# A change to a kernel

A Trainium2 kernel in Tile for eight cores. Each change is traced through the code before it is run; then its result is given, and at the end why.

## The inputs

From the reference program:

~~~python
kernel_name = 'mk_vit_tower_d1_tok_img256_r4_616a53'
~~~

The reference program's inputs, by name, type and shape, before any split over the cores:

~~~text
x: bfloat16 [32, 64, 64, 1]
L0_tok_p_w: bfloat16 [32, 3]
L0_tok_p_b: bfloat16 [32]
L0_tok_fw: bfloat16 [4, 2, 32, 32, 12, 12, 2]
L0_tok_w1_w: bfloat16 [4, 32, 32]
L0_tok_w1_b: bfloat16 [4, 32]
L0_tok_w2_w: bfloat16 [4, 32, 32]
L0_tok_w2_b: bfloat16 [4, 32]
L0_tok_q1_w: bfloat16 [4, 32]
L0_tok_q1_b: bfloat16 [4]
L0_tok_q2_w: bfloat16 [1, 4]
L0_tok_q2_b: bfloat16 [1]
L0_attn_Wq: bfloat16 [64, 512]
L0_attn_bq: bfloat16 [512]
L0_attn_Wk: bfloat16 [64, 512]
L0_attn_bk: bfloat16 [512]
L0_attn_Wv: bfloat16 [64, 512]
L0_attn_bv: bfloat16 [512]
L0_attn_Wu: bfloat16 [512, 64]
L0_attn_bu: bfloat16 [64]
L0_ffn_Wq_pk: bfloat16 [64, 512]
L0_ffn_pk_keys: bfloat16 [2, 64, 8, 32]
L0_ffn_Wq: bfloat16 [64, 512]
L0_ffn_keys_table: bfloat16 [32768, 64]
L0_ffn_values_table: bfloat16 [32768, 64]
L0_ffn_Wo: bfloat16 [512, 64]
~~~

## The kernel

This version passes the check below. Parts that the changes do not touch are left out, as marked.

~~~python
import numpy as np
import concourse.bass as bass
from concourse import mybir
F = mybir.ActivationFunctionType
OP = mybir.AluOpType
AX = mybir.AxisListType
BF = mybir.dt.bfloat16
HF = mybir.dt.float16
FP = mybir.dt.float32
def input_shard_spec():
    return {"x": (("core_a", "core_b", "hbm"), None, None, None)}
def V(t, p0, pn, off, dims):
    b = t[p0:p0 + pn]
    return bass.AP(b.tensor, b.offset + off, [list(b.ap[0])] + [list(d) for d in dims])
def _dft():
    n = np.arange(64)
    th = 2 * np.pi / 64
    kx = np.r_[0:12, 52:64]
    ky = np.arange(12)
    cyy, syy = np.cos(th * np.outer(n, ky)) / 8, np.sin(th * np.outer(n, ky)) / 8
    cxx, sxx = np.cos(th * np.outer(n, kx)) / 8, np.sin(th * np.outer(n, kx)) / 8
    wy = np.where(ky == 0, 1.0, 2.0)
    FY = np.zeros((2, 64, 2, 12, 2))
# ... lines 24 to 26 left out
    FY = FY.reshape(128, 48)
    IX = np.zeros((12, 2, 2, 2, 2, 2, 64))
    for h in range(2):
        for b in range(2):
            C, S = cxx[:, h * 12:h * 12 + 12].T, sxx[:, h * 12:h * 12 + 12].T
# ... lines 32 to 35 left out
    IX = np.concatenate([IX.reshape(96, 256), np.zeros((1, 256))])
    IX[96, :128] = 0.125
    IY = np.zeros((2, 16, 4, 2, 4, 32))
    FN = np.zeros((4, 32, 2, 4, 12, 2))
# ... lines 40 to 45 left out
    IY = IY.reshape(128, 256)
    FN = FN.reshape(128, 192)
    FX = np.zeros((2, 64, 2, 2, 12, 2, 2))
    for h in range(2):
        for b in range(2):
            C, S = cxx[:, h * 12:h * 12 + 12], sxx[:, h * 12:h * 12 + 12]
# ... lines 52 to 55 left out
    FX = FX.reshape(128, 192)
    lin = np.linspace(0.0, 1.0, 64).astype(np.float32).astype(np.float64)
    gx = np.broadcast_to(lin[:, None], (64, 64))
    gy = gx.T
    CG = np.zeros((4, 32, 2, 3, 12, 2, 2))
# ... lines 61 to 68 left out
    CG = CG.reshape(128, 288)
    I128 = np.eye(128)
    D32 = np.tile(np.eye(32), (4, 1))
    SO = np.zeros((32, 4, 4, 32))
    for o in range(4):
        SO[:, o, o] = 1.0
    SO = SO.reshape(128, 128)
    LG = np.repeat(np.eye(32), 4, axis=0)
    return dict(FY=FY, IX=IX, IY=IY, FX=FX, CG=CG, I128=I128, D32=D32, FN=FN, SO=SO, LG=LG)
def _pack16():
    d = _dft()
    cols, off, o = [], {}, 0
    for k in ("I128", "FY", "FX", "CG", "IX", "IY", "FN", "D32", "SO", "LG"):
        m = np.zeros((128, d[k].shape[1]), np.float16)
        m[:d[k].shape[0]] = d[k].astype(np.float16)
        off[k] = o
        o += m.shape[1]
        cols.append(m)
    return np.ascontiguousarray(np.concatenate(cols, 1)), off
def _pack32():
    lin = np.linspace(0.0, 1.0, 64).astype(np.float32)
    i = np.tile(np.arange(64), 2)
    m = np.zeros((128, 128 + 64 + 2), np.float32)
    m[:, :128] = np.eye(128)
    m[:, 128:192] = lin[None]
    m[:, 192] = lin[i]
    m[:, 193] = (i > 0)
    return m
def _packb():
    i = np.tile(np.arange(64), 2)[:, None]
    j = np.arange(64)[None]
    m = np.zeros((128, 256), np.float32)
    m[:, :64] = np.where(j >= i, -1e30, 0.0)
    m[:, 64:128] = np.where(j <= i, 0.0, -1e30)
    m[:, 128:] = np.eye(128)
    return m
def kernel(tc, ins, outs):
    _body(tc, ins, outs, None)
def _body(tc, ins, outs, dbg):
    from contextlib import ExitStack
    nc = tc.nc
    out = outs[0]
    PSUM = bass.MemoryType.PSUM
    p16, O16 = _pack16()
    c16_d = nc.inline_tensor(p16, name="c16")
    c32_d = nc.inline_tensor(_pack32(), name="c32")
    cb_d = nc.inline_tensor(_packb(), name="cbf")
    mm = nc.tensor.matmul
    def tap(name, ap):
        if dbg is not None and name in dbg:
            nc.gpsimd.dma_start(out=dbg[name], in_=ap)
    EG = mybir.EngineType
    def after(eng):
        for i in reversed(nc.cur_bb.bb.instructions):
            if i.engine == eng and "DMA" not in type(i).__name__:
                return tc.issue_after(i)
        raise RuntimeError("no instruction")
    flip = [0]
    def evac(out_, in_, eng=None):
        if eng is None:
            flip[0] ^= 1
            eng = "a" if flip[0] else "v"
        if eng == "a":
            nc.scalar.copy(out_, in_)
        elif eng == "v":
            nc.vector.tensor_copy(out_, in_)
        else:
            nc.gpsimd.tensor_copy(out_, in_)
    es = ExitStack()
    with es:
        cst = es.enter_context(tc.tile_pool(name="cst", bufs=1))
        tokes = es.enter_context(ExitStack())
        fwp = tokes.enter_context(tc.tile_pool(name="fwp", bufs=2))
        tk = tokes.enter_context(tc.tile_pool(name="tk", bufs=1))
        xs = cst.tile([128, 2, 64], BF, name="xs")
        c16 = cst.tile([128, p16.shape[1]], HF, name="c16t")
        c32 = cst.tile([128, 194], FP, name="c32t")
        cb = cst.tile([128, 256], BF, name="cbt")
        pcat = tk.tile([32, 32], BF, name="pcat")
        w1n = tk.tile([128, 32], BF, name="w1n")
        w2n = tk.tile([128, 32], BF, name="w2n")
        w2k = tk.tile([32, 4, 32], BF, name="w2k")
        q1T = tk.tile([32, 4], BF, name="q1T")
        b1r = tk.tile([128, 4, 32], BF, name="b1r")
        b2r = tk.tile([64, 4], BF, name="b2r")
        b2s = tk.tile([64, 4], FP, name="b2s")
        bsum = tk.tile([32, 5], BF, name="bsum")
        qbc = cst.tile([128, 9], BF, name="qbc")
        fws = []
        def load_fw(l, mid=None):
            t = fwp.tile([128, 9216], BF, name="fw", tag="fw")
            for h in range(2):
                src = ins["L0_tok_fw"][l, h].rearrange("i o x y c -> i (o x y c)")
                nc.sync.dma_start(out=t[64 * h:64 * h + 32, :], in_=src)
                if mid and h == 0:
                    mid()
                nc.sync.dma_start(out=t[64 * h + 32:64 * h + 64, 0:9215], in_=src[:, 1:9216])
            fws.append(t)
        nc.vector.memset(pcat[:], 0.0)
        nc.sync.dma_start(out=xs[:], in_=ins["x"][:, :, :, :].rearrange("(bp b2) x y c -> (b2 x) bp (y c)", bp=2))
        with nc.allow_non_contiguous_dma(reason="tiny"):
            nc.scalar.dma_start(out=pcat[:, 0:3], in_=ins["L0_tok_p_w"][:, :])
            nc.scalar.dma_start(out=pcat[:, 3:4], in_=ins["L0_tok_p_b"][:].rearrange("(p o) -> p o", o=1))
        def early():
            nc.sync.dma_start(out=c16[:], in_=c16_d[:, :])
            nc.sync.dma_start(out=w1n[:], in_=ins["L0_tok_w1_w"].rearrange("l o i -> (l o) i"))
            nc.sync.dma_start(out=w2n[:], in_=ins["L0_tok_w2_w"].rearrange("l o i -> (l o) i"))
        load_fw(0, early)
        nc.scalar.preload_act_table(F.Exp)
        with nc.allow_non_contiguous_dma(reason="tiny"):
            nc.gpsimd.dma_start(out=b1r[96:97, :, :], in_=ins["L0_tok_w1_b"].rearrange("(u l) o -> u l o", u=1))
# ... lines 180 to 191 left out
        load_fw(1)
        o_ = lambda k, w, p0=0, pn=128, e=0: c16[p0:p0 + pn, O16[k] + e:O16[k] + e + w]
        I16 = o_("I128", 128)
        I32 = c32[:, 0:128]
        Ib = cb[:, 128:256]
        wqkv = cst.tile([65, 3, 512], BF, name="wqkv")
        wu = cst.tile([128, 4, 64], BF, name="wu")
        bu = cst.tile([1, 64], BF, name="bu")
        wpk = cst.tile([64, 8, 2, 32], BF, name="wpk")
        wfq = cst.tile([64, 512], BF, name="wfq")
        wo = cst.tile([128, 4, 64], BF, name="wo")
        kn = cst.tile([64, 2, 256], BF, name="kn")
        def load_weights():
            for i, n in enumerate("qkv"):
                nc.sync.dma_start(out=wqkv[0:64, i, :], in_=ins["L0_attn_W" + n][:, :])
                nc.sync.dma_start(out=wqkv[64:65, i, :], in_=ins["L0_attn_b" + n][:].rearrange("(u e) -> u e", u=1))
            nc.sync.dma_start(out=wu[:], in_=ins["L0_attn_Wu"].rearrange("(k p) e -> p k e", p=128))
            nc.sync.dma_start(out=bu[:], in_=ins["L0_attn_bu"][:].rearrange("(u e) -> u e", u=1))
            for p in range(2):
                nc.sync.dma_start(out=wpk[:, :, p, :], in_=ins["L0_ffn_Wq_pk"][:, p * 256:p * 256 + 256].rearrange("e (h d) -> e h d", h=8))
            nc.sync.dma_start(out=wfq[:], in_=ins["L0_ffn_Wq"][:, :])
            nc.sync.dma_start(out=wo[:], in_=ins["L0_ffn_Wo"].rearrange("(k p) e -> p k e", p=128))
            nc.sync.dma_start(out=kn[:], in_=ins["L0_ffn_pk_keys"].rearrange("p k h d -> k p (h d)"))
        ones = cst.tile([1, 128], BF, name="ones")
        nc.gpsimd.memset(ones[:], 1.0)
        zt = cst.tile([128, 256], HF, name="zt")
        nc.gpsimd.memset(zt[:], 0.0)
        mhalf = cst.tile([128, 2], FP, name="mhalf")
        nc.gpsimd.memset(mhalf[:], -0.5)
        tabA = cst.tile([128, 6, 2, 32, 64], BF, name="tabA")
        K0X = cst.tile([128, 2, 32, 2, 64], BF, name="K0X")
        K0s = cst.tile([128, 2, 64], BF, name="K0s")
        K1X = cst.tile([128, 2, 4, 64], BF, name="K1X")
        KB = cst.tile([64, 8, 2, 64], BF, name="KB")
        KP = [cst.tile([128, 32, 128], BF, name="KP%d" % i) for i in range(3)]
        Q = [cst.tile([128, 256], HF, name="Q%d" % h) for h in range(8)]
        def load_tab(t, h, hs):
            for i, n in enumerate(("keys", "values")):
                for b in range(2):
                    src = ins["L0_ffn_%s_table" % n][h * 4096:(h + 1) * 4096, :].rearrange(
                        "(i b k) d -> b i (k d)", b=2, k=32)[b]
                    nc.sync.dma_start(out=V(t, 64 * b, 64, (hs * 2 + i) * 2048, [[1, 2048]]), in_=src)
        def load_kp(h):
            hg, hh = divmod(h, 4)
            kp = KP[h % len(KP)]
            nc.sync.dma_start(out=kp[0:32, :, :], in_=K0X[32 * hh:32 * hh + 32, hg].rearrange("p k b i -> p k (b i)"))
            nc.sync.dma_start(out=kp[32:64, :, :].rearrange("p (r a) i -> p r (a i)", r=16),
                              in_=V(K1X, 32 * hh, 32, hg * 256, [[0, 16], [1, 256]]))
        def prep_keys():
            nc.gpsimd.memset(KB[:], 0.0)
            for k in KP:
                nc.gpsimd.memset(k[64:128, :, :], -1.0)
            for h in range(8):
                nc.gpsimd.memset(Q[h][64:128, :], 0.0)
            for p in range(2):
                for hg in range(2):
                    ps = bank()
                    mm(ps[:, 0:64], lhsT=kn[:, p, hg * 128:hg * 128 + 128], rhs=I16[0:64, 0:64], start=True, stop=True)
                    if p == 0:
                        evac(K0s[:, hg], ps[:, 0:64], "v")
                        nc.gpsimd.tensor_copy(K0X[:, hg], V(K0s, 0, 128, hg * 64, [[1, 32], [32, 2], [0, 64]]))
                    else:
                        evac(K1X[:, hg], V(ps, 0, 128, 0, [[0, 4], [1, 64]]), "v")
            for h in range(8):
                hg, hh = divmod(h, 4)
                nc.sync.dma_start(out=KB[0:32, h, 0, :], in_=K0s[32 * hh:32 * hh + 32, hg])
                nc.sync.dma_start(out=KB[32:64, h, 1, :], in_=K1X[32 * hh:32 * hh + 32, hg, 0, :])
            for h in range(len(KP)):
                load_kp(h)
        H = tk.tile([128, 3, 12, 4, 2, 4, 2], HF, name="H")
        X1 = tk.tile([128, 2, 8, 16, 4], HF, name="X1")
        Y = tk.tile([128, 2, 2, 12, 32], HF, name="Y")
        nc.vector.memset(Y[:], 0.0)
        W1B = tk.tile([128, 4, 4, 32], BF, name="W1B")
        WE = tk.tile([128, 4, 32], BF, name="WE")
        WEN = tk.tile([128, 4, 32], BF, name="WEN")
        w2p = tk.tile([128, 4, 32], BF, name="w2p")
        w1p = tk.tile([128, 4, 32], BF, name="w1p")
        coef = tk.tile([128, 4, 8, 4], FP, name="coef")
        BASE = tk.tile([128, 2, 4, 64], FP, name="BASE")
        BS = tk.tile([128, 2, 2, 4, 64], HF, name="BS")
        pq = tokes.enter_context(tc.tile_pool(name="pq", bufs=1, space=PSUM))
        pp = tokes.enter_context(tc.tile_pool(name="pp", bufs=7, space=PSUM))
        bank = lambda: pp.tile([128, 512], FP, name="pb", tag="pb")
        ps = bank()
        xh = tk.tile([128, 128], HF, name="xh")
        nc.vector.tensor_copy(xh[:], xs[:].rearrange("p a b -> p (a b)"))
        mm(ps[:, 0:128], lhsT=xh[:], rhs=I16, start=True, stop=True)
        xT = tk.tile([128, 128], HF, name="xT")
        evac(xT[:], ps[:, 0:128], "a")
        ps = bank()
        mm(ps[:, 0:48], lhsT=xT[:], rhs=o_("FY", 48), start=True, stop=True)
        evac(Y[:, :, :, :, 0], ps[:, 0:48].rearrange("p (b k c) -> p b c k", b=2, k=12), "a")
        nc.vector.memset(H[:], 0.0)
        nc.vector.memset(W1B[:], 0.0)
        nc.vector.memset(X1[:], 0.0)
        ps = bank()
        pc4 = tk.tile([32, 4, 32], BF, name="pc4")
        nc.vector.tensor_copy(pc4[:], V(pcat, 0, 32, 0, [[0, 4], [1, 32]]))
        mm(ps[:, 0:32], lhsT=pc4[:].rearrange("p j i -> p (j i)"), rhs=I16[0:32, 0:32], start=True, stop=True)
        evac(WE[:, 3, :], ps[:, 0:32], "v")
        nc.vector.tensor_copy(w2p[:], V(w2n, 0, 128, 0, [[0, 4], [1, 32]]))
        nc.vector.tensor_copy(w1p[:], V(w1n, 0, 128, 0, [[0, 4], [1, 32]]))
        ps = bank()
        mm(ps[:, 0:128], lhsT=w2p[:].rearrange("p j i -> p (j i)"), rhs=I16, start=True, stop=True)
        evac(WE[:, 0:3, :], ps[:, 0:96].rearrange("p (l i) -> p l i", l=3), "v")
        nc.vector.tensor_scalar(WEN[:], WE[:], -1.0, None, op0=OP.mult)
        ps = bank()
# ... lines 300 to 302 left out
        def stepD(first):
            Z = tk.tile([128, 2, 3, 12, 4, 2], HF, name="Z", tag="Z", bufs=2)
# ... lines 305 to 343 left out
        Z = stepD(True)
        stepE(Z, 3, True)
        tap("H0", H[:])
        def qcoef():
            ps = bank()
            mm(ps[:, 0:4], lhsT=w2k[:].rearrange("o l i -> o (l i)"), rhs=q1T[:], start=True, stop=True)
            cc_ = tk.tile([128, 4], FP, name="cc_")
            evac(cc_[:], ps[:, 0:4], "v")
            ce = tk.tile([128, 32, 4], HF, name="ce")
            nc.vector.tensor_tensor(ce[:], V(c16, 0, 128, O16["LG"], [[1, 32], [0, 4]]), V(cc_, 0, 128, 0, [[0, 32], [1, 4]]), op=OP.mult)
            ps = bank()
            mm(ps[:, 0:128], lhsT=o_("SO", 128), rhs=ce[:].rearrange("p a m -> p (a m)"), start=True, stop=True)
            evac(coef[:], ps[:, 0:128].rearrange("p (l s m) -> p l s m", l=4, s=8), "v")
        qf = cst.tile([128, 9], FP, name="qf")
        def base():
            bs1 = tk.tile([32, 1], FP, name="bs1")
            nc.vector.tensor_reduce(bs1[:], bsum[:], axis=AX.X, op=OP.add)
            bs2 = tk.tile([32, 2], BF, name="bs2")
# ... lines 362 to 368 left out
            cA = tk.tile([128, 16], FP, name="cA")
# ... lines 370 to 372 left out
            cx = tk.tile([128, 4], FP, name="cx")
            nc.vector.scalar_tensor_tensor(cx[:], cA[:, 4:8], c32[:, 192:193], cA[:, 12:16], op0=OP.mult, op1=OP.add)
            for m in range(4):
                t = tk.tile([128, 64], FP, name="bt", tag="bt", bufs=2)
# ... lines 377 to 383 left out
        qacc = pq.tile([128, 2, 256], FP, name="qacc")
# ... lines 385 to 387 left out
        def qmm(l):
            for og in range(8):
                for bp in range(2):
                    for half in range(2):
                        mm(qacc[:, bp, half * 128:half * 128 + 128], lhsT=rrs[l][:, bp, half, og, :],
                           rhs=qrs[l][:, og].rearrange("p m y -> p (m y)"), start=False, stop=False)
        nc.gpsimd.tensor_scalar(b2s[:], b2r[:], 64.0, None, op0=OP.mult)
        for l in range(4):
            nc.gpsimd.tensor_scalar(V(X1, 96, 1, 0, [[512, 2], [64, 8], [1, 4]]), V(b1r, 96, 1, l * 32, [[0, 2], [4, 8], [1, 4]]),
                                    64.0, None, op0=OP.mult)
            QR = tk.tile([128, 8, 4, 32], HF, name="QR", tag="QR", bufs=2)
# ... lines 399 to 402 left out
            W = fws[l]
            G = tk.tile([128, 2, 36, 2, 4], HF, name="G", tag="G", bufs=2)
# ... lines 405 to 434 left out
            T = tk.tile([128, 2, 8, 128], HF, name="T", tag="T", bufs=1)
# ... lines 436 to 445 left out
            Rr = tk.tile([128, 2, 2, 8, 128], HF, name="R", tag="R", bufs=2)
# ... lines 447 to 460 left out
            if l < 3:
# ... lines 462 to 469 left out
                Z = stepD(False)
# ... lines 471 to 486 left out
        h0 = cst.tile([128, 2, 64], FP, name="h0")
        hm = cst.tile([128, 4, 2, 64], FP, name="hm")
        for bp in range(2):
# ... lines 490 to 497 left out
        def layernorm(src, nT):
            ag = sm.tile([128, 2, 2], FP, name="ag", tag="ag")
            for bp in range(2):
                st = sm.tile([128, 6], FP, name="st", tag="st")
                nc.vector.bn_stats(st[:], src[:, bp, :])
                nc.vector.bn_aggr(ag[:, bp, :], st[:])
            rs = sm.tile([128, 2], FP, name="rs", tag="rs")
            ve = sm.tile([128, 2], FP, name="ve", tag="ve")
            nc.vector.tensor_scalar(ve[:], ag[:, :, 1], 1e-5, None, op0=OP.add)
            nc.gpsimd.tensor_tensor(rs[:], ve[:], mhalf[:], op=OP.pow)
            for bp in range(2):
                nn = sm.tile([128, 64], HF, name="nn", tag="nn")
                nc.vector.tensor_scalar(nn[:], src[:, bp, :], ag[:, bp, 0:1], rs[:, bp:bp + 1], op0=OP.subtract, op1=OP.mult)
                ps = pm.tile([128, 512], FP, name="pm", tag="pm")
                mm(ps[0:64, 0:128], lhsT=nn[:], rhs=I16, start=True, stop=True)
                evac(nT[0:64, bp * 128:bp * 128 + 128], ps[0:64, 0:128], "av"[bp])
        h2 = cst.tile([128, 2, 64], FP, name="h2")
        with tc.tile_pool(name="sm", bufs=2) as sm, tc.tile_pool(name="at", bufs=1) as at, \
                tc.tile_pool(name="pm", bufs=4, space=PSUM) as pm, \
                tc.tile_pool(name="psc", bufs=2, space=PSUM) as psc:
            pbank = lambda: pm.tile([128, 512], FP, name="pm", tag="pm")
            nT = at.tile([65, 256], HF, name="nT")
            nc.gpsimd.memset(nT[64:65, :], 1.0)
            layernorm(h0, nT)
            qk = at.tile([128, 2, 4, 256], HF, name="qk")
# ... lines 523 to 532 left out
            vv = at.tile([128, 2, 512], HF, name="vv")
            sps = []
            for bp in range(2):
                sp = psc.tile([128, 2, 512], FP, name="sp", tag="sp")
# ... lines 537 to 546 left out
            for bp in range(2):
                for v in range(2):
                    mx = sm.tile([128, 4], FP, name="mx", tag="mx", bufs=4)
                    nc.vector.tensor_reduce(mx[:], sps[bp][:, v, 0:256].rearrange("p (h j) -> p h j", h=4), axis=AX.X, op=OP.max, negate=True)
                    eb = sm.tile([128, 4, 64], HF, name="eb", tag="eb", bufs=4)
# ... lines 552 to 558 left out
            for bp in range(2):
                for v in range(2):
                    eb = ebs[bp * 2 + v]
                    sv = sm.tile([128, 4], FP, name="sv", tag="sv", bufs=4)
                    nc.vector.tensor_reduce(sv[:], eb[:], axis=AX.X, op=OP.add)
                    rv = sm.tile([128, 4], FP, name="rv", tag="rv", bufs=4)
                    nc.vector.reciprocal(rv[:], sv[:])
                    pb = sm.tile([128, 4, 64], HF, name="pbt", tag="pbt", bufs=4)
                    nc.vector.scalar_tensor_tensor(pb[:], eb[:], c32[:, 193:194], V(rv, 0, 128, 0, [[1, 4], [0, 64]]), op0=OP.mult, op1=OP.mult)
                    tp = pbank()
                    for k in range(4):
                        for b2 in range(2):
                            r = 64 * b2
                            mm(tp[r:r + 64, k * 64:k * 64 + 64], lhsT=pb[r:r + 64, k, :], rhs=I16[r:r + 64, r:r + 64],
                               start=True, stop=True, tile_position=(r, r))
                    pt = sm.tile([128, 4, 64], HF, name="pt", tag="pt", bufs=4)
                    evac(pt[:].rearrange("p h i -> p (h i)"), tp[:, 0:256], "a")
                    pts[bp, v] = pt
            OT = at.tile([128, 4, 256], HF, name="OT")
            for bp in range(2):
                op_ = psc.tile([128, 2, 512], FP, name="sp", tag="sp")
                for v in range(2):
                    c = 64 * v
                    for k in range(4):
                        for b2 in range(2):
                            r = 64 * b2
                            mm(op_[c:c + 64, b2, k * 64:k * 64 + 64], lhsT=vv[r:r + 64, bp, (2 * k + v) * 64:(2 * k + v) * 64 + 64],
                               rhs=pts[bp, v][r:r + 64, k, :], start=True, stop=True, tile_position=(r, c))
                for b2 in range(2):
                    evac(OT[:, :, bp * 128 + b2 * 64:bp * 128 + b2 * 64 + 64], op_[:, b2, 0:256].rearrange("p (k t) -> p k t", k=4), "av"[b2])
                fp = pbank()
                mm(fp[:, 0:64], lhsT=ones[:], rhs=bu[:], start=True, stop=False)
                for k in range(4):
                    mm(fp[:, 0:64], lhsT=OT[:, k, bp * 128:bp * 128 + 128], rhs=wu[:, k, :], start=False, stop=(k == 3))
                nc.vector.tensor_tensor(h2[:, bp, :], fp[:, 0:64], h0[:, bp, :], op=OP.add)
            for b in range(2):
                tap("h2%d" % b, h2[:, b, :])
        res = cst.tile([128, 2, 64], BF, name="res")
        with tc.tile_pool(name="sm2", bufs=2) as sm, tc.tile_pool(name="ff", bufs=1) as ff, \
                tc.tile_pool(name="pu", bufs=4, space=PSUM) as pu, tc.tile_pool(name="pk", bufs=1, space=PSUM) as pk, \
                tc.tile_pool(name="pm3", bufs=2, space=PSUM) as pm, tc.tile_pool(name="pt3", bufs=1, space=PSUM) as ptk:
            abank = lambda: pm.tile([128, 512], FP, name="pm", tag="pm")
            tbank = lambda: ptk.tile([128, 512], FP, name="pt", tag="pt")
            n2T = ff.tile([64, 256], HF, name="n2T")
            q2 = ff.tile([64, 8, 256], HF, name="q2")
            tabB = ff.tile([128, 2, 2, 32, 64], BF, name="tabB")
            for h in range(2):
                load_tab(tabB, 6 + h, h)
            rz = [ff.tile([128, 2], FP, name="rz%d" % h) for h in range(8)]
            C2 = [ff.tile([128, 2, 2], HF, name="C2%d" % h) for h in range(8)]
            OT = [ff.tile([128, 256], HF, name="OT2%d" % k) for k in range(4)]
            ORD = {EG.PE, EG.Activation, EG.DVE, EG.Pool}
            RECT = [(0, 1, 16), (1, 1, 8), (2, 2, 5), (4, 4, 3), (8, 8, 1)]
            def qproj(h):
                ps = pu.tile([128, 512], FP, name="up", tag="up")
                for u in range(2):
                    mm(ps[0:64, u * 256:u * 256 + 256], lhsT=wpk[:, h + u].rearrange("e p d -> e (p d)"), rhs=n2T[:], start=True, stop=True)
                for u in range(2):
                    evac(Q[h + u][0:64, :], ps[0:64, u * 256:u * 256 + 256], "av"[u])
            def q2proj(h):
                for v in range(0, 4, 2):
                    ps = pu.tile([128, 512], FP, name="up", tag="up")
                    for u in range(2):
                        mm(ps[0:64, u * 256:u * 256 + 256], lhsT=wfq[:, (h + v + u) * 64:(h + v + u) * 64 + 64], rhs=n2T[:], start=True, stop=True)
                    nc.scalar.mul(q2[0:64, h + v:h + v + 2, :].rearrange("p a b -> p (a b)"), ps[0:64, :], 0.125)
            def topk(h, eng, d1=4, d2=5):
                ps = tbank()
                for bp in range(2):
                    mm(ps[:, bp * 128:bp * 128 + 128], lhsT=Q[h][0:64, bp * 128:bp * 128 + 128],
                       rhs=KB[:, h].rearrange("p a b -> p (a b)"), start=True, stop=True)
                yield 1
                A = sm.tile([128, 2, 2, 16], FP, name="A", tag="A")
                for w in range(2):
                    ss = [ps[:, w * 128 + p * 64:w * 128 + p * 64 + 64] for p in range(2)]
                    ts = [sm.tile([128, 64], FP, name="tt", tag="tt", bufs=4) for p in range(2)]
                    for p in range(2):
                        nc.vector.max(A[:, w, p, 0:8], ss[p])
                    for p in range(2):
                        nc.vector.match_replace(ts[p][:], A[:, w, p, 0:8], ss[p], -3e38)
                    for p in range(2):
                        nc.vector.max(A[:, w, p, 8:16], ts[p][:])
                    if w == 0:
                        yield 1
                Cd = sm.tile([128, 2, 54], FP, name="Cd", tag="Cd")
                o = 0
                for (r0, rn, sn) in RECT:
                    eng.tensor_tensor(V(Cd, 0, 128, o, [[54, 2], [sn, rn], [1, sn]]),
                                            V(A, 0, 128, r0, [[32, 2], [1, rn], [0, sn]]),
                                            V(A, 0, 128, 16, [[32, 2], [0, rn], [1, sn]]), op=OP.add)
                    o += rn * sn
                yield d1
                Vt = sm.tile([128, 2, 16], FP, name="Vt", tag="Vt")
                ts = [sm.tile([128, 54], FP, name="t2", tag="t2", bufs=4) for w in range(2)]
                for w in range(2):
                    nc.vector.max(Vt[:, w, 0:8], Cd[:, w, :])
                for w in range(2):
                    nc.vector.match_replace(ts[w][:], Vt[:, w, 0:8], Cd[:, w, :], -3e38)
                for w in range(2):
                    nc.vector.max(Vt[:, w, 8:16], ts[w][:])
                c = sm.tile([128, 2], FP, name="c", tag="c")
                nc.vector.scalar_tensor_tensor(c[:], Vt[:, :, 0], -60.0, Vt[:, :, 15], op0=OP.add, op1=OP.max)
                eng.tensor_scalar(c[:], c[:], 0.0015, None, op0=OP.add)
                cs = C2[h]
                eng.tensor_copy(cs[:, :, 0], c[:])
                eng.tensor_tensor(cs[:, :, 1], c[:], cs[:, :, 0], op=OP.subtract)
                ez = sm.tile([128, 2, 16], FP, name="ez", tag="ez")
                eng.tensor_tensor(ez[:], Vt[:], V(c, 0, 128, 0, [[1, 2], [0, 16]]), op=OP.subtract)
                yield d2
                ps = abank()
                for bp in range(2):
                    mm(ps[64:66, bp * 128:bp * 128 + 128], lhsT=C2[h][:, bp, :], rhs=I16, start=True, stop=True, tile_position=(0, 64))
                nc.scalar.activation(ez[:], ez[:], F.Exp)
                yield 1
                evac(Q[h][64:66, :], ps[64:66, 0:256], "a")
                z = sm.tile([128, 2], FP, name="z", tag="z")
                nc.vector.tensor_reduce(z[:], ez[:], axis=AX.X, op=OP.add)
                nc.vector.reciprocal(rz[h][:], z[:])
            def attend(h, kv):
                kvs = sm.tile([128, 2, 128], HF, name="kvs", tag="kvs", bufs=4)
                for bp in range(2):
                    if h == 7 and bp == 1:
                        nc.vector.tensor_scalar(kvs[:, bp, :], kv[:, bp * 128:bp * 128 + 128], rz[h][:, bp:bp + 1], None, op0=OP.mult)
                    else:
                        nc.scalar.mul(kvs[:, bp, :], kv[:, bp * 128:bp * 128 + 128], rz[h][:, bp:bp + 1])
                if h == 0:
                    tap("kv0", kvs[:].rearrange("p a b -> p (a b)"))
                yield 1 if h > 5 else 2
                ps = abank()
                for bp in range(2):
                    mm(ps[0:64, bp * 128:bp * 128 + 128], lhsT=kvs[:, bp, 0:64], rhs=I16, start=True, stop=True)
                yield 1
                ks = sm.tile([64, 256], HF, name="ks", tag="ks")
                evac(ks[:], ps[0:64, 0:256], "a")
                yield 1 if h > 5 else 2
                sp = abank()
                mm(sp[:, 0:128], lhsT=Ib, rhs=V(cb, 0, 128, 64, [[0, 2], [1, 64]]), start=True, stop=False)
                for bp in range(2):
                    for b2 in range(2):
                        tsl = slice(bp * 128 + b2 * 64, bp * 128 + b2 * 64 + 64)
                        mm(sp[64 * b2:64 * b2 + 64, bp * 64:bp * 64 + 64], lhsT=q2[:, h, tsl], rhs=ks[:, tsl],
                           start=False, stop=(bp == 1), tile_position=(0, 64 * b2))
                yield 1
                mx = sm.tile([128, 2], FP, name="mx", tag="mx")
                nc.vector.tensor_reduce(mx[:], sp[:, 0:128].rearrange("p (a j) -> p a j", a=2), axis=AX.X, op=OP.max, negate=True)
                yield 1
                eb = sm.tile([128, 2, 64], FP, name="eb", tag="eb")
                sv = sm.tile([128, 2], FP, name="sv", tag="sv")
                for bp in range(2):
                    nc.scalar.activation(eb[:, bp, :], sp[:, bp * 64:bp * 64 + 64], F.Exp, bias=mx[:, bp:bp + 1], accum_out=sv[:, bp:bp + 1])
                yield 1
                rv = sm.tile([128, 2], FP, name="rv", tag="rv")
                nc.vector.reciprocal(rv[:], sv[:])
                pb = sm.tile([128, 2, 64], HF, name="pbt", tag="pbt")
                (nc.vector if h == 7 else nc.gpsimd).tensor_tensor(pb[:], eb[:], V(rv, 0, 128, 0, [[1, 2], [0, 64]]), op=OP.mult)
                yield 1 if h > 5 else 3
                tp = abank()
                for bp in range(2):
                    for b2 in range(2):
                        r = 64 * b2
                        mm(tp[r:r + 64, bp * 64:bp * 64 + 64], lhsT=pb[r:r + 64, bp, :], rhs=I16[r:r + 64, r:r + 64],
                           start=True, stop=True, tile_position=(r, r))
                yield 1
                pt = sm.tile([128, 2, 64], HF, name="pt", tag="pt")
                evac(pt[:].rearrange("p h i -> p (h i)"), tp[:, 0:128], "a")
                yield 1 if h > 5 else 2
                c = 64 * (h % 2)
                for b2 in range(2):
                    r = 64 * b2
                    op = abank()
                    for bp in range(2):
                        mm(op[c:c + 64, bp * 64:bp * 64 + 64], lhsT=kvs[r:r + 64, bp, 64:128], rhs=pt[r:r + 64, bp, :],
                           start=True, stop=True, tile_position=(r, c))
                    yield 1
                    evac(OT[h // 2][c:c + 64, :].rearrange("p (a b t) -> p b a t", a=2, b=2)[:, b2],
                         op[c:c + 64, 0:128].rearrange("p (a t) -> p a t", a=2), "av"[b2])
                    if b2 == 0:
                        yield 1
            live = []
            def spawn(g, now, d=0):
                live.append([now + d, g])
            def tick(now):
                for it in list(live):
                    while it[0] <= now:
                        try:
                            it[0] = max(now, it[0]) + next(it[1])
                        except StopIteration:
                            live.remove(it)
                            break
            def drain():
                t = 10 ** 6
                while live:
                    tick(t)
                    t += 1
            def late(f, *a):
                f(*a)
                return
                yield
            layernorm(h2, n2T)
            qproj(0)
            for _ in topk(0, nc.vector):
                pass
            qproj(2)
            spawn(topk(1, nc.gpsimd, 3, 2), -1)
            tick(-1)
            spawn(late(qproj, 4), 1)
            spawn(late(qproj, 6), 2)
            spawn(late(q2proj, 0), 3)
            spawn(late(q2proj, 4), 5)
            pend = []
            kvt = [None]
            def accum(now, h, n, Wt):
                if n == 0:
                    kvt[0] = pk.tile([128, 512], FP, name="kv", tag="kv")
                    mm(kvt[0][:, 0:256], lhsT=I16, rhs=zt[:], start=True, stop=False)
                kv = kvt[0]
                tab, hs = (tabA, h) if h < 6 else (tabB, h - 6)
                for u in range(4):
                    kt = n * 4 + u
                    for bp in range(2):
                        mm(kv[:, bp * 128:bp * 128 + 128], lhsT=Wt[:, u * 256 + bp * 128:u * 256 + bp * 128 + 128],
                           rhs=V(tab, 0, 128, hs * 4096 + kt * 64, [[2048, 2], [1, 64]]), start=False, stop=(kt == 31 and bp == 1))
                if n == 7:
                    spawn(attend(h, kv), now)
            hold = [0]
            def flow(now, lag, most=2):
                k = 0
                while len(pend) > lag and now >= hold[0] and k < most:
                    n = pend[0][1]
                    accum(now, *pend.pop(0))
                    k += 1
                    if n == 7:
                        hold[0] = now + 2
                        break
            POOLN = (1, 4, 6)
            LAG = 6
            with tc.manual_schedule(engines=ORD):
                for h in range(8):
                    if h + 2 < 8:
                        spawn(topk(h + 2, nc.gpsimd), h * 8 + 3)
                    if 0 < h < 6:
                        load_kp(h + 2)
                    kp = KP[h % 3]
                    for n in range(8):
                        now = h * 8 + n
                        E = ff.tile([128, 1024], BF, name="E", tag="E", bufs=6)
                        for v in range(2):
                            up = pu.tile([128, 512], FP, name="up", tag="up")
                            for u in range(2):
                                mm(up[:, u * 256:u * 256 + 256], lhsT=kp[:, n * 4 + v * 2 + u, :], rhs=Q[h][:], start=True, stop=True)
                            nc.scalar.activation(E[:, v * 512:v * 512 + 512], up[:], F.Exp)
                        M = ff.tile([128, 1024], BF, name="M", tag="M", bufs=6)
                        nc.vector.tensor_scalar(M[:], E[:], 1.0, None, op0=OP.is_ge)
                        Wt = ff.tile([128, 1024], BF, name="Wt", tag="Wt", bufs=LAG + 4)
                        (nc.gpsimd if n in POOLN and (h, n) != (7, 6) else nc.vector).tensor_tensor(Wt[:], E[:], M[:], op=OP.mult)
                        pend.append((h, n, Wt))
                        flow(now, LAG)
# ... lines 815 to 821 left out
            for bp in range(2):
                fp = abank()
                for k in range(4):
                    mm(fp[:, 0:64], lhsT=OT[k][:, bp * 128:bp * 128 + 128], rhs=wo[:, k, :], start=(k == 0), stop=(k == 3))
                nc.vector.tensor_tensor(res[:, bp, :], fp[:, 0:64], h2[:, bp, :], op=OP.add)
        ov = out[:, :, :].rearrange("(r bp b2) x y -> (b2 x) r bp y", bp=2, b2=2)
        if dbg is not None:
            nc.sync.dma_start(out=out[0:4].rearrange("(bp b2) x y -> (b2 x) bp y", bp=2), in_=res[:])
            return
        every = cst.tile([128, 8, 128], BF, name="every")
        mine = res[:].rearrange("p a b -> p (a b)")
        with tc.collective(replica_groups=[list(range(8))], shared_outs=[every[:]], sems=1) as cc:
            (recv,) = cc.sems
            cc.remote_dma_broadcast_einops(every[:], mine, remote_sem=recv, repeat="R p f -> S p R f")
            cc.wait_inc(recv, 16, acquire=[every[:]])
        for bp in range(2):
            nc.sync.dma_start(out=ov[:, :, bp, :], in_=every[:, :, bp * 64:bp * 64 + 64])
~~~

## The check

Each version is built for the chip and then run in the instruction-level simulator with its race detector on. The run must end, and the outputs must be finite and agree with the reference within bounds. A version can fail by a data race, a semaphore race, a deadlock, NaN or inf, wrong values, a read of memory that it has not written, or a refusal by the build. The simulator fills memory that was never written with NaN and refuses most reads of bytes that still belong to an earlier tile. Tile gives a tile its slot at its first write; tiles of one tag take their slots in the order in which the code first writes them, while other ready work may be reordered; a deadlock over slots is found when the kernel is built.

## Change 1, to the kernel above

~~~diff
--- before.py
+++ after.py
@@ -1,3 +1,4 @@
+import ml_dtypes
 import numpy as np
 import concourse.bass as bass
 from concourse import mybir
@@ -88,11 +89,12 @@
 def _pack32():
     lin = np.linspace(0.0, 1.0, 64).astype(np.float32)
     i = np.tile(np.arange(64), 2)
-    m = np.zeros((128, 128 + 64 + 2), np.float32)
+    m = np.zeros((128, 128 + 64 + 3), np.float32)
     m[:, :128] = np.eye(128)
     m[:, 128:192] = lin[None]
     m[:, 192] = lin[i]
     m[:, 193] = (i > 0)
+    m[:, 194] = -1.0 * (np.arange(128) % 64 >= 48)
     return m
 def _packb():
     i = np.tile(np.arange(64), 2)[:, None]
@@ -102,6 +104,12 @@
     m[:, 64:128] = np.where(j <= i, 0.0, -1e30)
     m[:, 128:] = np.eye(128)
     return m
+def _packsel():
+    m = np.zeros((2, 2, 8, 8, 2, 64), np.float32)
+    for b in range(2):
+        for p in range(8):
+            m[:, b, p, p, b] = 1.0
+    return m.reshape(32, 1024).astype(ml_dtypes.bfloat16)
 def kernel(tc, ins, outs):
     _body(tc, ins, outs, None)
 def _body(tc, ins, outs, dbg):
@@ -113,6 +121,7 @@
     c16_d = nc.inline_tensor(p16, name="c16")
     c32_d = nc.inline_tensor(_pack32(), name="c32")
     cb_d = nc.inline_tensor(_packb(), name="cbf")
+    sel_d = nc.inline_tensor(_packsel(), name="sel")
     mm = nc.tensor.matmul
     def tap(name, ap):
         if dbg is not None and name in dbg:
@@ -142,7 +151,7 @@
         tk = tokes.enter_context(tc.tile_pool(name="tk", bufs=1))
         xs = cst.tile([128, 2, 64], BF, name="xs")
         c16 = cst.tile([128, p16.shape[1]], HF, name="c16t")
-        c32 = cst.tile([128, 194], FP, name="c32t")
+        c32 = cst.tile([128, 195], FP, name="c32t")
         cb = cst.tile([128, 256], BF, name="cbt")
         pcat = tk.tile([32, 32], BF, name="pcat")
         w1n = tk.tile([128, 32], BF, name="w1n")
@@ -219,11 +228,12 @@
         mhalf = cst.tile([128, 2], FP, name="mhalf")
         nc.gpsimd.memset(mhalf[:], -0.5)
         tabA = cst.tile([128, 6, 2, 32, 64], BF, name="tabA")
-        K0X = cst.tile([128, 2, 32, 2, 64], BF, name="K0X")
         K0s = cst.tile([128, 2, 64], BF, name="K0s")
-        K1X = cst.tile([128, 2, 4, 64], BF, name="K1X")
+        K0P = cst.tile([128, 2, 2, 128], BF, name="K0P")
+        K1X = cst.tile([128, 2, 16, 64], BF, name="K1X")
         KB = cst.tile([64, 8, 2, 64], BF, name="KB")
-        KP = [cst.tile([128, 32, 128], BF, name="KP%d" % i) for i in range(3)]
+        KP = cst.tile([128, 8, 8, 128], BF, name="KP")
+        KS = cst.tile([128, 8, 2, 128], BF, name="KS")
         Q = [cst.tile([128, 256], HF, name="Q%d" % h) for h in range(8)]
         def load_tab(t, h, hs):
             for i, n in enumerate(("keys", "values")):
@@ -231,16 +241,16 @@
                     src = ins["L0_ffn_%s_table" % n][h * 4096:(h + 1) * 4096, :].rearrange(
                         "(i b k) d -> b i (k d)", b=2, k=32)[b]
                     nc.sync.dma_start(out=V(t, 64 * b, 64, (hs * 2 + i) * 2048, [[1, 2048]]), in_=src)
-        def load_kp(h):
-            hg, hh = divmod(h, 4)
-            kp = KP[h % len(KP)]
-            nc.sync.dma_start(out=kp[0:32, :, :], in_=K0X[32 * hh:32 * hh + 32, hg].rearrange("p k b i -> p k (b i)"))
-            nc.sync.dma_start(out=kp[32:64, :, :].rearrange("p (r a) i -> p r (a i)", r=16),
-                              in_=V(K1X, 32 * hh, 32, hg * 256, [[0, 16], [1, 256]]))
         def prep_keys():
+            for g in range(2):
+                nc.sync.dma_start(out=KP[64 * g + 32:64 * g + 64, :, :, :].rearrange("r h p i -> r h (p i)"),
+                                  in_=bass.AP(sel_d, 0, [[1024, 32], [0, 8], [1, 1024]]))
             nc.gpsimd.memset(KB[:], 0.0)
-            for k in KP:
-                nc.gpsimd.memset(k[64:128, :, :], -1.0)
+            nc.gpsimd.memset(K0P[:], 0.0)
+            nc.gpsimd.memset(KS[32:64], 0.0)
+            nc.gpsimd.tensor_copy(V(KS, 32, 32, 0, [[64, 32], [1, 32]]), V(c16, 32, 32, O16["D32"], [[0, 32], [1, 32]]))
+            nc.gpsimd.memset(KS[64:128], 0.0)
+            nc.gpsimd.memset(V(KS, 64, 64, 32, [[64, 32], [1, 32]]), -1.0)
             for h in range(8):
                 nc.gpsimd.memset(Q[h][64:128, :], 0.0)
             for p in range(2):
@@ -249,15 +259,21 @@
                     mm(ps[:, 0:64], lhsT=kn[:, p, hg * 128:hg * 128 + 128], rhs=I16[0:64, 0:64], start=True, stop=True)
                     if p == 0:
                         evac(K0s[:, hg], ps[:, 0:64], "v")
-                        nc.gpsimd.tensor_copy(K0X[:, hg], V(K0s, 0, 128, hg * 64, [[1, 32], [32, 2], [0, 64]]))
+                        for c in range(2):
+                            for hl in range(2):
+                                nc.gpsimd.tensor_copy(V(K0P, 0, 128, hg * 256 + c * 128 + 32 + hl * 16, [[64, 2], [8, 2], [1, 8]]),
+                                                      V(K0s, 0, 128, hg * 64 + c * 8, [[16, 2], [32, 2], [1, 8]]))
                     else:
-                        evac(K1X[:, hg], V(ps, 0, 128, 0, [[0, 4], [1, 64]]), "v")
+                        evac(K1X[:, hg, 0], ps[:, 0:64], "v")
+                        nc.gpsimd.tensor_copy(K1X[:, hg, 1:16], V(K1X, 0, 128, hg * 1024, [[0, 15], [1, 64]]))
             for h in range(8):
                 hg, hh = divmod(h, 4)
-                nc.sync.dma_start(out=KB[0:32, h, 0, :], in_=K0s[32 * hh:32 * hh + 32, hg])
-                nc.sync.dma_start(out=KB[32:64, h, 1, :], in_=K1X[32 * hh:32 * hh + 32, hg, 0, :])
-            for h in range(len(KP)):
-                load_kp(h)
+                hs = slice(32 * hh, 32 * hh + 32)
+                nc.sync.dma_start(out=KB[0:32, h, 0, :], in_=K0s[hs, hg])
+                nc.sync.dma_start(out=KB[32:64, h, 1, :], in_=K1X[hs, hg, 0, :])
+                nc.sync.dma_start(out=KS[0:32, h].rearrange("d c m -> d (c m)"), in_=K0P[hs, hg].rearrange("d c m -> d (c m)"))
+                for g in range(2):
+                    nc.sync.dma_start(out=KP[64 * g:64 * g + 32, h].rearrange("d p i -> d (p i)"), in_=K1X[hs, hg].rearrange("d r i -> d (r i)"))
         H = tk.tile([128, 3, 12, 4, 2, 4, 2], HF, name="H")
         X1 = tk.tile([128, 2, 8, 16, 4], HF, name="X1")
         Y = tk.tile([128, 2, 2, 12, 32], HF, name="Y")
@@ -595,7 +611,7 @@
                 tap("h2%d" % b, h2[:, b, :])
         res = cst.tile([128, 2, 64], BF, name="res")
         with tc.tile_pool(name="sm2", bufs=2) as sm, tc.tile_pool(name="ff", bufs=1) as ff, \
-                tc.tile_pool(name="pu", bufs=4, space=PSUM) as pu, tc.tile_pool(name="pk", bufs=1, space=PSUM) as pk, \
+                tc.tile_pool(name="pu", bufs=2, space=PSUM) as pu, tc.tile_pool(name="pk", bufs=1, space=PSUM) as pk, \
                 tc.tile_pool(name="pm3", bufs=2, space=PSUM) as pm, tc.tile_pool(name="pt3", bufs=1, space=PSUM) as ptk:
             abank = lambda: pm.tile([128, 512], FP, name="pm", tag="pm")
             tbank = lambda: ptk.tile([128, 512], FP, name="pt", tag="pt")
@@ -604,24 +620,25 @@
             tabB = ff.tile([128, 2, 2, 32, 64], BF, name="tabB")
             for h in range(2):
                 load_tab(tabB, 6 + h, h)
+            QM = [ff.tile([128, 2, 256], HF, name="QM%d" % h) for h in range(8)]
             rz = [ff.tile([128, 2], FP, name="rz%d" % h) for h in range(8)]
             C2 = [ff.tile([128, 2, 2], HF, name="C2%d" % h) for h in range(8)]
             OT = [ff.tile([128, 256], HF, name="OT2%d" % k) for k in range(4)]
             ORD = {EG.PE, EG.Activation, EG.DVE, EG.Pool}
             RECT = [(0, 1, 16), (1, 1, 8), (2, 2, 5), (4, 4, 3), (8, 8, 1)]
             def qproj(h):
-                ps = pu.tile([128, 512], FP, name="up", tag="up")
+                ps = pu.tile([128, 1024], FP, name="up", tag="up")
                 for u in range(2):
                     mm(ps[0:64, u * 256:u * 256 + 256], lhsT=wpk[:, h + u].rearrange("e p d -> e (p d)"), rhs=n2T[:], start=True, stop=True)
                 for u in range(2):
                     evac(Q[h + u][0:64, :], ps[0:64, u * 256:u * 256 + 256], "av"[u])
             def q2proj(h):
                 for v in range(0, 4, 2):
-                    ps = pu.tile([128, 512], FP, name="up", tag="up")
+                    ps = pu.tile([128, 1024], FP, name="up", tag="up")
                     for u in range(2):
                         mm(ps[0:64, u * 256:u * 256 + 256], lhsT=wfq[:, (h + v + u) * 64:(h + v + u) * 64 + 64], rhs=n2T[:], start=True, stop=True)
-                    nc.scalar.mul(q2[0:64, h + v:h + v + 2, :].rearrange("p a b -> p (a b)"), ps[0:64, :], 0.125)
-            def topk(h, eng, d1=4, d2=5):
+                    nc.scalar.mul(q2[0:64, h + v:h + v + 2, :].rearrange("p a b -> p (a b)"), ps[0:64, 0:512], 0.125)
+            def topk(h, eng, d1=4, d2=4, d3=1):
                 ps = tbank()
                 for bp in range(2):
                     mm(ps[:, bp * 128:bp * 128 + 128], lhsT=Q[h][0:64, bp * 128:bp * 128 + 128],
@@ -664,12 +681,21 @@
                 ez = sm.tile([128, 2, 16], FP, name="ez", tag="ez")
                 eng.tensor_tensor(ez[:], Vt[:], V(c, 0, 128, 0, [[1, 2], [0, 16]]), op=OP.subtract)
                 yield d2
-                ps = abank()
+                ps = tbank()
                 for bp in range(2):
                     mm(ps[64:66, bp * 128:bp * 128 + 128], lhsT=C2[h][:, bp, :], rhs=I16, start=True, stop=True, tile_position=(0, 64))
                 nc.scalar.activation(ez[:], ez[:], F.Exp)
                 yield 1
                 evac(Q[h][64:66, :], ps[64:66, 0:256], "a")
+                yield d3
+                sp = tbank()
+                for c_ in range(2):
+                    mm(sp[:, c_ * 256:c_ * 256 + 256], lhsT=KS[:, h, c_, :], rhs=Q[h][:], start=True, stop=True)
+                yield d3
+                hi = sm.tile([128, 512], HF, name="hi", tag="hi")
+                evac(hi[:], sp[:], "a")
+                yield d3
+                nc.vector.scalar_tensor_tensor(QM[h][:].rearrange("p c t -> p (c t)"), hi[:], c32[:, 194:195], sp[:], op0=OP.mult, op1=OP.add)
                 z = sm.tile([128, 2], FP, name="z", tag="z")
                 nc.vector.tensor_reduce(z[:], ez[:], axis=AX.X, op=OP.add)
                 nc.vector.reciprocal(rz[h][:], z[:])
@@ -758,7 +784,7 @@
             for _ in topk(0, nc.vector):
                 pass
             qproj(2)
-            spawn(topk(1, nc.gpsimd, 3, 2), -1)
+            spawn(topk(1, nc.gpsimd, 1, 1), -1)
             tick(-1)
             spawn(late(qproj, 4), 1)
             spawn(late(qproj, 6), 2)
@@ -773,10 +799,10 @@
                 kv = kvt[0]
                 tab, hs = (tabA, h) if h < 6 else (tabB, h - 6)
                 for u in range(4):
-                    kt = n * 4 + u
+                    kt = (u // 2) * 16 + (n // 4) * 8 + 2 * (n % 4) + u % 2
                     for bp in range(2):
                         mm(kv[:, bp * 128:bp * 128 + 128], lhsT=Wt[:, u * 256 + bp * 128:u * 256 + bp * 128 + 128],
-                           rhs=V(tab, 0, 128, hs * 4096 + kt * 64, [[2048, 2], [1, 64]]), start=False, stop=(kt == 31 and bp == 1))
+                           rhs=V(tab, 0, 128, hs * 4096 + kt * 64, [[2048, 2], [1, 64]]), start=False, stop=(n == 7 and u == 3 and bp == 1))
                 if n == 7:
                     spawn(attend(h, kv), now)
             hold = [0]
@@ -794,18 +820,16 @@
             with tc.manual_schedule(engines=ORD):
                 for h in range(8):
                     if h + 2 < 8:
-                        spawn(topk(h + 2, nc.gpsimd), h * 8 + 3)
-                    if 0 < h < 6:
-                        load_kp(h + 2)
-                    kp = KP[h % 3]
+                        spawn(topk(h + 2, nc.gpsimd), h * 8 + 1)
                     for n in range(8):
                         now = h * 8 + n
                         E = ff.tile([128, 1024], BF, name="E", tag="E", bufs=6)
-                        for v in range(2):
-                            up = pu.tile([128, 512], FP, name="up", tag="up")
-                            for u in range(2):
-                                mm(up[:, u * 256:u * 256 + 256], lhsT=kp[:, n * 4 + v * 2 + u, :], rhs=Q[h][:], start=True, stop=True)
-                            nc.scalar.activation(E[:, v * 512:v * 512 + 512], up[:], F.Exp)
+                        up = pu.tile([128, 1024], FP, name="up", tag="up")
+                        for w in range(2):
+                            for g in range(2):
+                                mm(up[:, g * 512 + w * 256:g * 512 + w * 256 + 256], lhsT=KP[64 * g:64 * g + 64, h, 2 * (n % 4) + w, :],
+                                   rhs=QM[h][64 * g:64 * g + 64, n // 4, :], start=True, stop=True, tile_position=(64 * g, 0))
+                        nc.scalar.activation(E[:], up[:], F.Exp)
                         M = ff.tile([128, 1024], BF, name="M", tag="M", bufs=6)
                         nc.vector.tensor_scalar(M[:], E[:], 1.0, None, op0=OP.is_ge)
                         Wt = ff.tile([128, 1024], BF, name="Wt", tag="Wt", bufs=LAG + 4)
~~~

### Trace

1. Hunks in order.
 - `ml_dtypes` import.
 - `_pack32` and `c32` grow to 195 columns; column 194 is -1 on rows with p%64 >= 48.
 - `_packsel` gives a [32,1024] bf16 constant, `sel_d`.
 - `K0X` and the three `KP` buffers go. `K0P` [128,2,2,128], `K1X` with 16 repeats, one `KP` [128,8,8,128] and `KS` [128,8,2,128] come in.
 - `load_kp` goes; `prep_keys` fills the new tiles.
 - Pool `pu` goes from 4 one-bank tiles to 2 two-bank tiles.
 - `QM` [128,2,256] times 8 is added.
 - `topk` gets a `KS` stage, its second bank comes from `tbank`, and its delays change.
 - `accum` remaps `kt`. The main loop uses K=64 row tiles and one 1024-wide Exp.

2. Do the shapes of `_packsel` and its DMA agree? The axes are (hl2, b2, r8, p8, b'2, i64), so there are 32 rows and 8·2·64 = 1024 columns. `m[:, b, p, p, b] = 1.0` fills [2,64]. The destination `KP[64 * g + 32:64 * g + 64, :, :, :]` becomes [32,8,1024]; the source is `[[1024, 32], [0, 8], [1, 1024]]`. Counts and bf16 dtype match, and a source may repeat.

3. Is all of `KP` written? Rows 64g+32..64g+63 come from the sel DMA for all h. Rows 64g..64g+31 come per h from `K1X[hs, hg]`: 16·64 = 1024 elements against 8·128 = 1024. Since g is 0 and 1, all 128 partitions are covered. `K1X[:, hg, 0]` is evacuated, and repeats 1..15 are copied from offset hg·1024, the right row length for [2,16,64].

4. Is all of `KS` written?
 - Rows 0..31 come from `K0P[hs, hg]`, 256 elements per h.
 - Rows 32..63 are zeroed, then get an identity at 32 blocks of step 64, so output rows 64g+0..31 carry q1. `D32` is eye(32) tiled four times, so its rows 32..63 are an eye.
 - Rows 64..127 are zeroed, then set to -1 at block columns 32..63; the last ends at 31·64+64 = 2048, the row length.

 `K0P` is zeroed whole before the copies. All writers are traced tile accesses, so Tile orders them. Nothing unwritten is read.

5. Does the algebra equal the old score? `K0P` column c·128 + g·64 + 32 + hl·16 + b·8 + r takes `K0s` column b·32 + g·16 + c·8 + r. The old code used b·32 + kt, so kt = 16g + 8c + r. The sel constant picks r = p and b = b'. The loop uses p = 2(n%4)+w, c = n//4, and `up` column g·512 + w·256, so u = 2g+w. `accum` has `(u // 2) * 16 + (n // 4) * 8 + 2 * (n % 4) + u % 2`.
 - n=0, u=0: kt = 0, on both sides.
 - n=5, u=3: 16+8+2+1 = 27; main loop g=1, c=1, p=3 gives 27.
 - n=7, u=3: 16+8+6+1 = 31.

 `stop` now falls at n=7, u=3, bp=1, the last matmul issued.

6. Is the threshold still subtracted exactly? `sp` on rows 32..63 of each group is K0·q0 minus Q rows 64 and 65; Q rows 66..127 are zero. Both hl halves hold the same value. Rows below 48 get hi·(-0)+sp, rounded to fp16; rows from 48 get sp - hi. The selection adds the two halves, about 22 bits, so precision is close to the old sum. A NaN would need hi infinite, beyond fp16; scores of this size give no sign of that.

7. Operands of the new instructions. `scalar_tensor_tensor` has one PSUM tensor input, `sp`; the others are in SBUF, and the PSUM page allows one. Pool touches only SBUF. Matmuls mix bf16 `lhsT` and fp16 `rhs`, both 2-byte types. Each matmul output is 256 fp32 columns inside one bank. The two-bank Exp is allowed: the errata page says one instruction may read several PSUM banks.

8. Do the row tiles collide? `tile_position=(64 * g, 0)` writes `g * 512`, so row tile 0 uses the first bank and row tile 64 the second. The Trainium skill (PSUM) forbids different row tiles in one bank at once; here they never share one. The w=0 and w=1 outputs share a bank with `start=True` each, but each is one matmul in disjoint columns. The second clears bits, not data.

9. Space. PSUM banks: pu 4, pk 1, pm 2, ptk 1, which is 8. In SBUF, per partition, 41 KiB of `K0X`, `K1X` and `KP` becomes 25 KiB; `QM` adds 8 KiB and `hi` 2 KiB. The total falls.

10. Is `QM[h]` written before use? With defaults, topk(h+2) spawned at 8h+1 steps at offsets 1, 2, 3, 7, 11, 12, 13, 14, 15. topk(2) writes `QM` at 15, first read at 16; topk(7) writes at 55, read at 56. topk(1) with delays 1, 1 steps from -1 to 7, read at 8. topk(0) runs whole beforehand. The regular call of `tick` is in the lines left out.

11. Can the single `tbank` slot deadlock? At tick 11, topk(2), older in `live`, emits its second `tbank` matmul. topk(3) opened its bank at 9 and reads w=1 at 11, emitted afterwards. So PE waits on DVE work that is later in the code. Does that DVE work need a later PE instruction? The w=1 `max` needs only the matmul of tick 9. Earlier DVE work at tick 11 is M and Wt, whose PE sources were emitted before the tick. `attend` steps never emit a matmul and its DVE reader within one step. No cycle arises.

12. The same pattern at tick 3 involves topk(1) and topk(2). The work between them is `q2proj(0)`, whose evacuation is `nc.scalar.mul`, not DVE. `qproj`, which does have a DVE evacuation, runs at ticks 1 and 2, when no PE wait of this kind is open: at tick 1 topk(1) emits its w=1 reads before topk(2) writes. At ticks 13 to 15 the `KS` bank is alone, since the next first write is at 17. First writes stay in code order.

13. Do the `sm` tags hold? `ez` lives from offset 7 to 15, and the next topk writes its own at 15 after the older one's step; with two buffers this fits. `hi` lives one tick.

14. Removed waits: `load_kp` rewrote `KP` slots during the loop; now `KP` is static, so its write-after-read orderings are not needed. The `c32` load itself is among the left-out lines; the verdict rests on the printed ones.

15. No fault was found. The riskiest new access is the second `tbank` write issued ahead of another topk's last reads. It is closed by the w=1 `nc.vector.max(A[:, w, p, 0:8], ss[p])`, which depends only on a matmul two ticks older. The forecast is that the version passes, with remaining doubt over slot scheduling and the bf16 inline constant.

Verdict before the run: it passes the check (chance of passing: 80 in 100).

### Result

The version passed the check.

## Why change 1 passed

A near version deadlocked:

~~~text
concourse.bass_interp.DeadlockException: Deadlock detected!
Tile pm_2998 (needed by I-2999, InstMatmult from kernel.py::686) is waiting for a slot of tag 'pm' (without tag= or offset=, a tile's tag is its name) of pool 'pm3' (bufs=2); all of that tag's slots are held by pm_2961, pm_2995.
If the tiles on a line above must be live at the same time, raise bufs= for their tag or give some of them another tag.
Core 0, ins I-3000, InstMatmult from kernel.py::686 deadlocked waiting for instruction I-2999, InstMatmult from kernel.py::686 to start in instruction I-3000
[cut]
~~~

From that version to this one:

~~~diff
--- before.py
+++ after.py
@@ -682,5 +682,5 @@
                 eng.tensor_tensor(ez[:], Vt[:], V(c, 0, 128, 0, [[1, 2], [0, 16]]), op=OP.subtract)
                 yield d2
-                ps = abank()
+                ps = tbank()
                 for bp in range(2):
                     mm(ps[64:66, bp * 128:bp * 128 + 128], lhsT=C2[h][:, bp, :], rhs=I16, start=True, stop=True, tile_position=(0, 64))
@@ -785,5 +785,5 @@
                 pass
             qproj(2)
-            spawn(topk(1, nc.gpsimd, 2, 1), -1)
+            spawn(topk(1, nc.gpsimd, 1, 1), -1)
             tick(-1)
             spawn(late(qproj, 4), 1)
~~~

The place most likely to break was PSUM slot use under the fixed engine orders of `tc.manual_schedule(engines=ORD)`. The line that keeps it right is `ps = tbank()` before the `C2[h]` matmul in `topk`.

The near version took that bank from `pm` (bufs=2), which `attend` also uses. Its message has this matmul waiting for a `pm` slot while pm_2961 and pm_2995 hold both. The printed delays suggest a likely meeting at tick 27, if `tick` follows `flow` (those lines are left out):
- attend(1)'s `sp`, written at 26, is released by its Exp at 28.
- attend(0)'s `op`, written at 27, is released by its evacuation at 28.
- topk(4)'s C2 matmul, at 27, is a third tile.

Both releases stand on ScalarE behind the Exp of `up` at 28, whose matmuls stand behind C2 on TensorE. That closes a cycle.

The other line that differs does not touch this meeting. With delays 2 and 1, topk(1) would write `QM` at tick 8, after the main loop's first read of it in that tick; with 1 and 1 it writes at tick 7. The message does not report that second fault.

The kernel before the change also used `abank()` there, but its spawn at `h * 8 + 3` and `d2=5` put C2 at tick 30, when only one other `pm` tile is live.

With `tbank`, the slot for topk(2)'s C2 at tick 11 waits only for topk(3)'s w=1 reads, whose matmul was issued at 9. The rule, that a slot's release must not stand behind its waiter, comes from the code and the message.

On a chip. No chip run of this version is shown, and a pass in the simulator leaves that open.

The trace in hindsight. The forecast was right. One detail of step 15 is wrong: the last read of the bank is not the w=1 `nc.vector.max` but the `nc.vector.match_replace` after it, which also reads `ss[p]`. It needs no later matmul either, so the conclusion stands. Steps 11 and 12 decided it: the single `tbank` slot is crossed by two topk generators, but the awaited DVE reads need only matmuls issued earlier. The recount holds: 41 KiB becomes 25 + 8 + 2 = 35 KiB, eight PSUM banks, and `QM` written at offset 15 before its read at 16.

The trace listed the move to `tbank` but did not ask what it relieves: three live tiles in the two `pm` slots. Nor did it recount `pm` for `attend` alone, where the same timeline gives two live tiles at tick 27.

Steps 10 to 12 rest on the left-out call of `tick`. The pass settles the doubts over slots and the bf16 inline constant for this build and simulation.

To carry over. When delays of interleaved generators change under a fixed engine order, list the live tiles of each PSUM tag tick by tick, and, where all slots of a tag are held, check that at least one slot's release does not stand, on its own engine, behind work that needs the waiting matmul.
